# A change to a kernel

A Trainium2 kernel in raw Bass. Each change is traced through the code before it is run; then its result is given, and at the end why.

## The inputs

From the reference program:

~~~python
kernel_name = 'mk_gnn_ffn_d1_gnn_r8_b538a9'
_drawn_inputs = setup_inputs
def setup_inputs(seed: int=0):
    np.random.seed(seed)
    _w = jnp.asarray
    def _rec_inputs():
        import jax
        import jax.numpy as jnp
        _gk = jax.random.key(seed)
        x = -6.415e-05 + 1 * jax.random.normal(jax.random.fold_in(_gk, 1), (2500, 512), jnp.float32)
        src = jax.random.randint(jax.random.fold_in(_gk, 2), (80000,), 0, 2500, jnp.int32)
        dst = jax.random.randint(jax.random.fold_in(_gk, 3), (80000,), 0, 2500, jnp.int32)
        _o = jnp.argsort(dst, stable=True)
        src = src[_o]
        dst = dst[_o]
        return (x, src, dst)
    x, src, dst = _rec_inputs()
    def _L0_gnn_setup():
        import jax, jax.numpy as jnp
        import numpy as np
        N_NODES = 2500
        key = jax.random.key(seed)
        ks = jax.random.split(key, 6)
        d = 512
        E = 80000
        x = jax.random.normal(ks[0], (N_NODES, d), dtype=jnp.float32)
        edge_index = jax.random.randint(ks[1], (2, E), 0, N_NODES, dtype=jnp.int64)
        s = 1.0 / np.sqrt(d)
        W1 = jax.random.uniform(ks[2], (d, d), jnp.float32, -s, s)
        b1 = jax.random.uniform(ks[3], (d,), jnp.float32, -s, s)
        W2 = jax.random.uniform(ks[4], (d, d), jnp.float32, -s, s)
        b2 = jax.random.uniform(ks[5], (d,), jnp.float32, -s, s)
        return {'x': x, 'edge_index': edge_index, 'W1': W1, 'b1': b1, 'W2': W2, 'b2': b2}
    _L0_gnn_all = _L0_gnn_setup()
    _L0_gnn_in = {k: v for k, v in _L0_gnn_all.items() if k in ('W1', 'b1', 'W2', 'b2')}
    del _L0_gnn_all
    def _L0_ffn_setup():
        import jax, jax.numpy as jnp
        import numpy as np
        B, L, D, H, E, K = (8, 1024, 512, 256, 8, 2)
        SCALE = 0.02
        key = jax.random.key(seed)
        ks = jax.random.split(key, 6)
        return {'x': jax.random.normal(ks[0], (B, L, D), dtype=jnp.float32), 'Wg': jax.random.normal(ks[1], (D, E), dtype=jnp.float32) * SCALE, 'W1': jax.random.normal(ks[2], (E, D, H), dtype=jnp.float32) * SCALE, 'b1': jax.random.normal(ks[3], (E, H), dtype=jnp.float32) * SCALE, 'W2': jax.random.normal(ks[4], (E, H, D), dtype=jnp.float32) * SCALE, 'b2': jax.random.normal(ks[5], (E, D), dtype=jnp.float32) * SCALE}
    _L0_ffn_all = _L0_ffn_setup()
    _L0_ffn_in = {k: v for k, v in _L0_ffn_all.items() if k in ('Wg', 'W1', 'b1', 'W2', 'b2')}
    del _L0_ffn_all
    return {'x': x, 'src': src, 'dst': dst, 'L0_gnn_W1': _L0_gnn_in['W1'], 'L0_gnn_b1': _L0_gnn_in['b1'], 'L0_gnn_W2': _L0_gnn_in['W2'], 'L0_gnn_b2': _L0_gnn_in['b2'], 'L0_ffn_Wg': _L0_ffn_in['Wg'], 'L0_ffn_W1': _L0_ffn_in['W1'], 'L0_ffn_b1': _L0_ffn_in['b1'], 'L0_ffn_W2': _L0_ffn_in['W2'], 'L0_ffn_b2': _L0_ffn_in['b2']}
def setup_inputs(seed=0):
    import zlib
    import numpy as np
    out = dict(_drawn_inputs(seed))
    spreads = {}
    factors = {'L0_gnn_b1': 8.0, 'L0_gnn_b2': 3.601, 'L0_ffn_b1': 36.336, 'L0_ffn_b2': 6.562}
    for name, (base, spread) in spreads.items():
        noise = np.random.default_rng([zlib.crc32(name.encode()), seed]).standard_normal(out[name].shape)
        drawn = base * np.exp(spread * noise) if base else spread * noise
        out[name] = jnp.asarray(drawn.astype(out[name].dtype))
    for name, factor in factors.items():
        out[name] = (out[name] * factor).astype(out[name].dtype)
    return out
~~~

## The kernel

This version passes the check below. Parts that the changes do not touch are left out, as marked.

~~~python
from contextlib import ExitStack
import concourse.bass as bass
from concourse import mybir
F32 = mybir.dt.float32
F32R = mybir.dt.float32r
F16 = mybir.dt.float16
BF16 = mybir.dt.bfloat16
I32 = mybir.dt.int32
U32 = mybir.dt.uint32
ALU = mybir.AluOpType
ACT = mybir.ActivationFunctionType
AX = mybir.AxisListType
N, D, E = 2500, 512, 80000
P = 125
T = N // P
KC = D // 128
CH = 128
NCH = E // CH
CPP = NCH // P
W = 20
NW = N // W
MW = W * T
HW = W // 2
MH = MW // 2
KS = 4
SL = 2 * KS
FULL = 255
ROWS = 640
G = 5
GN = N // G
WG = NW // G
PARTS = 5
WP = WG // PARTS
TP = T // PARTS
LOOK = 3
RING = 4
NE, H, HC = 8, 256, 2
B = 256
NB = (2 * N + NE * (B - 1)) // B
MOST = -(-N // B)
SPREAD = 8
NT = 2 * (NB + 1)
PAD = 256
SCALE = 32768.0
XB = 3
CUTS = (slice(0, 112), slice(112, P))
FAR = -1.0e4
EPS = 1e-5
ROUND = 12582912.0
def gnn_moe(nc, x, src, dst, gW1, gb1, gW2, gb2, Wg, eW1, eb1, eW2, eb2, out):
    ctx = ExitStack()
    with ctx:
        def sem(name):
            return ctx.enter_context(nc.semaphore(name))
        def allocator(stack):
            return lambda name, shape, dt: stack.enter_context(nc.sbuf_tensor(name, shape, dt))
        edge_rows = nc.dram_tensor("edge_rows", [ROWS, 2 * CH], F32).ap()
        spans_d = nc.dram_tensor("spans_d", [2, NCH], F32).ap()
        xt_d = nc.dram_tensor("xt_d", [N, D], F32).ap()
        range_d = nc.dram_tensor("range_d", [1, 2 * NW + 1], I32).ap()
        counts_d = nc.dram_tensor("counts_d", [2, 128, T, N], BF16).ap()
# ... lines 62 to 73 left out
        sb = allocator(graph)
# ... lines 75 to 90 left out
        hot_key = sb("hot_key", [128, RING, SL, MH], F16)
        hot_lo = sb("hot_lo", [128, RING, SL, 128], F16)
# ... lines 93 to 103 left out
        sb = allocator(early)
# ... lines 105 to 131 left out
        sb = allocator(late)
# ... lines 133 to 144 left out
        sb = allocator(ffn)
# ... lines 146 to 151 left out
                at_tile = allocator(spread)("at_tile", [P, 2 * T, NT], F16)
# ... lines 153 to 156 left out
        eb1_col = sb("eb1_col", [128, NE * HC], F32)
        token_i = sb("token_i", [128, NT], I32)
        expert_i = sb("expert_i", [1, NB], I32)
        end_i = sb("end_i", [1, NE], I32)
        chosen = sb("chosen", [P, 2, T, NE], F32)
        shifted = sb("shifted", [P, T, NE], F32)
        total = sb("total", [P, T], F32)
# ... lines 164 to 166 left out
        share_pair = sb("share_pair", [P, 2, 2 * T, 2], F16)
        lane = sb("lane", [128, NT], F32)
# ... lines 169 to 175 left out
        sb = allocator(route)
        before = sb("before", [P, P], F16)
# ... lines 178 to 187 left out
        picked = sb("picked", [P, 2, T, NE], F32)
        dest = sb("dest", [P, 2 * T], F32)
        dest_tile = sb("dest_tile", [P, 2 * T], F32)
        dest_tile16 = sb("dest_tile16", [P, 2 * T], F16)
        dest_row = sb("dest_row", [P, 2 * T], F16)
        iota_128 = sb("iota_128", [P, 128], F16)
        iota_nt = sb("iota_nt", [P, NT], F16)
        iota_n = sb("iota_n", [P, 2, T], F16)
        iota_p = sb("iota_p", [P, 1], F32)
        iota_k = sb("iota_k", [1, NB], F32)
        ends_before = sb("ends_before", [1, NB, NE], F32)
        expert_f = sb("expert_f", [1, NB], F32)
        route.close()
        work = ExitStack()
        sb = allocator(work)
# ... lines 203 to 207 left out
        token_part = allocator(parts)("token_part", [P, 2 * T, 2, NT], F16)
# ... lines 209 to 214 left out
        psum = ctx.enter_context(nc.psum_tensor("psum", [128, 8, 512], F32))
        WIN, AGG, SM = 0, 2, 6
        names = (
# ... lines 218 to 224 left out
            "spare_out x2_landed route_tables chosen_ready ranked slots_known at_tile_ready parts_ready spread_ready spread_done tokens_ready "
            "shifted_ready exp_ready score_parts score_spread targets_ready "
            "ew_in_a ew_in_b w_hi_ready w_lo_ready eb_in b2_in_a b2_in_b xg_in_a xg_in_b xg_in_c x_now_ready turned xT_hi_ready xT_ready up_done "
            "gelu_ready he_ready down_done y0_taken y1_taken y_scaled y_out_a y_out_b").split()
        S = {n: sem(n) for n in names}
        block = ctx.enter_context(nc.Block())
        x_tiles = x.rearrange("(p t) d -> p t d", t=T)
# ... lines 232 to 236 left out
        y_out = [S["y_out_a"], S["y_out_b"]]
        b2_in = [S["b2_in_a"], S["b2_in_b"]]
        def stepper(eng, s):
            count = [0]
            def step(ins):
                ins.then_inc(s, 1)
                count[0] += 1
                eng.wait_ge(s, count[0])
            return step
        def mlp1_chunks(part):
            return {0: (0, 1), 1: (2, 3)}.get(part, ())
        def mlp2_tiles(part):
            return {3: (0, 1), 4: (2, 3)}.get(part, ())
        @block.sync
        def _(sp):
# ... lines 252 to 297 left out
            def store(g, tiles):
                for q in tiles:
                    n = 4 * g + q
                    rows = slice(n * P, (n + 1) * P)
                    sp.wait_ge(S["xt_ready"], n + 1)
                    for cut in CUTS:
                        sp.dma_start(out[rows, :][cut], x2[cut, q % 2]).then_inc(x2_out[q % 2], 16)
                        sp.dma_start(xt_d[rows, :][cut], xt[cut, q]).then_inc(x2_out[q % 2], 16)
            def group_counts(n, g):
                return counts[:, g % 2], counts_d[n, :, :, g * GN:(g + 1) * GN]
            def load_expert(e):
                if e >= 2:
                    sp.wait_ge(S["w_hi_ready"], e - 1)
                    sp.wait_ge(S["w_lo_ready"], e - 1)
                sp.dma_start(w_raw[:, e % 2, 0].rearrange("p (k h) -> p k h", k=KC),
                             eW1[e].rearrange("(k p) h -> p k h", p=128)).then_inc(ew_in[e % 2], 16)
                sp.dma_start(w_raw[:, e % 2, 1].rearrange("p (k h) -> p k h", k=HC),
                             eW2[e].rearrange("(k p) h -> p k h", p=128)).then_inc(ew_in[e % 2], 16)
            sp.dma_start(out[N:N + PAD, :], x[0:PAD, :]).then_inc(S["spare_out"], 16)
            for it in range(G + 3):
                if 0 <= it - 3:
# ... lines 319 to 338 left out
                sp.wait_ge(x2_out[b], 64 * 2 * G)
            sp.wait_ge(S["spare_out"], 16)
            sp.sem_inc(S["x2_landed"], 1)
            for e in range(3, NE):
                if e == 4:
                    sp.wait_ge(S["gate_done"], T)
                    sp.dma_start(eb1_col[:], eb1.rearrange("e (k p) -> p (e k)", p=128), allow_slow_non_contiguous=True).then_inc(S["eb_in"], 16)
                load_expert(e)
            sp.wait_ge(S["slots_known"], 1)
            sp.wait_ge(S["spread_done"], 1)
            for k in range(NB):
                expert = sp.value_load(expert_i[0:1, k:k + 1], min_val=0, max_val=NE - 1)
                if k >= 2:
                    sp.wait_ge(S["y0_taken"], k)
                    sp.wait_ge(S["y1_taken"], k)
                sp.dma_start(b2_now[:, k % 2], eb2[bass.ds(expert, 1), :].broadcast_to([128, D])).then_inc(b2_in[k % 2], 16)
            for b in range(2):
                sp.wait_ge(y_out[b], 32 * ((NB + 1 - b) // 2))
        @block.gpsimd
        def _(pool):
# ... lines 359 to 385 left out
            pool.iota(iota_lo[:], pattern=[[1, 128]], base=0, channel_multiplier=0, **small)
            pool.iota(win_base[:], pattern=[[MH, 2], [MW, NW]], base=0, channel_multiplier=0, **small).then_inc(S["tables"], 1)
            def low_parts(a, b):
                for t in range(a, b):
                    pool.wait_ge(S["xn_hi_ready"], t + 1)
                    pool.tensor_tensor(xn_lo[:, t], xn[:, t % 2], xn_hi[:, t], ALU.subtract).then_inc(S["xn_lo_ready"], 1)
# ... lines 392 to 399 left out
            for n, (hi, lo, s) in enumerate(((W1_hi, W1_lo, S["w1_in"]), (W2_hi, W2_lo, S["w2_in"]))):
                pool.wait_ge(s, 16)
                step(pool.tensor_copy(hi[:], W_raw[:]))
                pool.tensor_tensor(lo[:], W_raw[:], hi[:].bitcast(F32), ALU.subtract).then_inc(S["w_split"], 1)
            def split_low(e):
                pool.wait_ge(ew_in[e % 2], 32 * (e // 2 + 1))
                pool.wait_ge(S["w_hi_ready"], e + 1)
                pool.tensor_tensor(w1_lo[e][:], w_raw[:, e % 2, 0].rearrange("p (k h) -> p k h", k=KC), w1_hi[e][:].bitcast(F32), ALU.subtract)
                pool.tensor_tensor(w2_lo[e][:], w_raw[:, e % 2, 1].rearrange("p (k h) -> p k h", k=HC), w2_hi[e][:].bitcast(F32), ALU.subtract)\
                    .then_inc(S["w_lo_ready"], 1)
# ... lines 410 to 425 left out
            pool.wait_ge(S["gate_done"], T)
            pool.iota(iota_128[:], pattern=[[1, 128]], base=0, channel_multiplier=0, **small)
            pool.iota(iota_nt[:], pattern=[[1, NT]], base=0, channel_multiplier=0, **small)
            pool.iota(iota_n[:], pattern=[[0, 2], [1, T]], base=0, channel_multiplier=0, **small)
            pool.iota(iota_p[:], pattern=[[0, 1]], base=1, channel_multiplier=1, **small)
            pool.iota(lane[:].rearrange("p (k i) -> p k i", i=2), pattern=[[0, NT // 2], [128, 2]], base=N + 1, channel_multiplier=1, **small)
            pool.iota(iota_k[:], pattern=[[1, NB]], base=0, channel_multiplier=0, **small)
            pool.memset(ones16[:], 1.0)
            pool.memset(before[:], 1.0)
# ... lines 435 to 437 left out
            pool.affine_select(out=goes_on[:], in_=goes_on[:], compare_op=ALU.is_gt, fill=0.0, base=0,
                               pattern=[[0, NE], [1, T]], channel_multiplier=0).then_inc(S["route_tables"], 1)
            def gather(k):
                if k >= XB:
                    pool.wait_ge(S["x_now_ready"], k - XB + 1)
                for i in range(2):
                    pool.indirect_dma_start(out=xg[:, k % XB, i], out_offset=None, in_=xt_d[:, :],
                                            in_offset=bass.IndirectOffsetOnAxis(ap=token_i[:, 2 * k + i:2 * k + i + 1], axis=0),
                                            bounds_check=N - 1).then_inc(xg_in[k % XB], 16)
            def add_rows(k):
                if k >= 1:
                    pool.wait_ge(y_out[(k - 1) % 2], 32 * ((k - 1) // 2 + 1))
                for i in range(2):
                    pool.wait_ge(S["y_scaled"], 2 * k + i + 1)
                    pool.indirect_dma_start(out=out[:, :], in_=y[:, k % 2, i], in_offset=None,
                                            out_offset=bass.IndirectOffsetOnAxis(ap=target_i[:, 2 * k + i:2 * k + i + 1], axis=0),
                                            bounds_check=N + PAD - 1, compute_op=ALU.add).then_inc(y_out[k % 2], 16)
            for e in range(3, NE - 2):
                split_low(e)
            pool.wait_ge(S["tokens_ready"], 1)
            for k in range(XB):
                gather(k)
            for k in range(NB):
                if k == 0:
                    pool.wait_ge(S["targets_ready"], 1)
                if k + XB <= NB:
                    gather(k + XB)
                if k in (0, 1):
                    split_low(NE - 2 + k)
                add_rows(k)
        @block.scalar
        def _(act):
            step = stepper(act, S["act_step"])
            for n, (raw, s) in enumerate(((gW1, S["w1_in"]), (gW2, S["w2_in"]))):
# ... lines 472 to 474 left out
                if n == 0:
                    act.dma_start(Wg_sb[:], Wg.rearrange("(k p) e -> p k e", p=128)).then_inc(S["small_in"], 16)
                    act.dma_start(b1_col[:], gb1.rearrange("(k p) -> p k", p=128), allow_slow_non_contiguous=True).then_inc(S["small_in"], 16)
                    act.dma_start(b2_row[:], gb2.rearrange("(o n) -> o n", o=1).broadcast_to([P, D])).then_inc(S["small_in"], 16)
                    act.wait_ge(S["tables"], 2)
                    for t in range(T):
# ... lines 481 to 488 left out
            def load_residual(g, q):
                n = 4 * g + q
                if n >= 2:
                    act.wait_ge(S["x2_ready"], n - 1)
                for cut in CUTS:
                    act.dma_start(x_res[cut, q % 2], x[n * P:(n + 1) * P, :][cut]).then_inc(res_in[q % 2], 16)
            def std2s(g, tiles):
                for q in tiles:
                    act.wait_ge(S["x2_ready"], 4 * g + q + 1)
                    act.activation(ln2[:, q % 2, 8:9], ln2[:, q % 2, 7:8], ACT.Sqrt, bias=eps_t[0:P, 0:1])\
                       .then_inc(S["std2_ready"], 1)
                    if q < 2:
                        load_residual(g, q + 2)
            def gate_rows(g, tiles):
                for q in tiles:
                    n = 4 * g + q
                    act.wait_ge(S["xt_turned"], n + 1)
                    if q == 0 and g + 1 < G:
                        act.wait_ge(S["h1_split"], 4 * (g + 2))
                    if q >= 2:
                        act.wait_ge(S["gate_done"], n - 1)
                    act.activation(h1[:, q % 2], psum[:, SM + q % 2, 0:KC * P], ACT.Copy).then_inc(S["xt_T_ready"], 1)
            def split_high(e):
                act.wait_ge(ew_in[e % 2], 32 * (e // 2 + 1))
                act.activation(w1_hi[e][:], w_raw[:, e % 2, 0].rearrange("p (k h) -> p k h", k=KC), ACT.Copy)
                act.activation(w2_hi[e][:], w_raw[:, e % 2, 1].rearrange("p (k h) -> p k h", k=HC), ACT.Copy).then_inc(S["w_hi_ready"], 1)
            for it in range(G + 3):
                g = it - 2
                for part in range(PARTS):
# ... lines 518 to 533 left out
                    for j in range(WP):
                        if it < G:
                            w = WG * it + WP * part + j
                            act.wait_ge(S["win_done"], w + 1)
                            if part == 0 and j == 0 and it >= 2:
                                act.wait_ge(S["agg_done"], it - 1)
# ... lines 540 to 567 left out
            split_high(4)
            act.wait_ge(S["at_tile_ready"], 1)
            act.activation(token_part[:, :, 0], at_tile[:], ACT.Copy, scale=iota_p[:]).then_inc(S["parts_ready"], 1)
            split_high(5)
            split_high(6)
            def turned_high(k):
                for i in range(2):
                    act.wait_ge(S["turned"], 2 * k + i + 1)
                    act.activation(xT_hi[:, :, i * 128:(i + 1) * 128], psum[:, i].rearrange("p (c n) -> p c n", c=KC), ACT.Copy)\
                       .then_inc(S["xT_hi_ready"], 1)
            def take_block(k):
                act.wait_ge(xg_in[k % XB], 32 * (k // XB + 1))
                if k >= 1:
                    act.wait_ge(S["turned"], 2 * k)
                act.activation(x_now[:], xg[:, k % XB], ACT.Copy).then_inc(S["x_now_ready"], 1)
            take_block(0)
            turned_high(0)
            take_block(1)
            act.wait_ge(S["score_spread"], 1)
            split_high(7)
            act.wait_ge(S["eb_in"], 16)
            act.wait_ge(S["slots_known"], 1)
            act.wait_ge(S["targets_ready"], 1)
            for k in range(NB):
                expert = act.value_load(expert_i[0:1, k:k + 1], min_val=0, max_val=NE - 1)
                for m in range(HC):
                    act.wait_ge(S["up_done"], HC * k + m + 1)
                    if k >= 1:
                        act.wait_ge(S["he_ready"], HC * (k - 1) + m + 1)
                    act.activation(he[:, m], psum[:, 2 + m, 0:B], ACT.Gelu, bias=eb1_col[:, bass.ds(expert * HC + m, 1)])\
                       .then_inc(S["gelu_ready"], 1)
                turned_high(k + 1)
                if k + 2 <= NB:
                    take_block(k + 2)
                for i, taken in enumerate((S["y0_taken"], S["y1_taken"])):
                    act.wait_ge(taken, k + 2)
                    act.activation(y[:, k % 2, i], y[:, k % 2, i], ACT.Copy, scale=slot_score[:, 2 * k + i:2 * k + i + 1])\
                       .then_inc(S["y_scaled"], 1)
        @block.vector
        def _(dve):
# ... lines 608 to 617 left out
            step(dve.scalar_tensor_tensor(edge_a[:], lo_part, -float(T), src_v, ALU.mult, ALU.add))
            dve.scalar_tensor_tensor(key_part, dst_v, float(T), edge_a[:], ALU.mult, ALU.add).then_inc(S["keys_ready"], 1)
            def normalise(t):
                dve.wait_ge(x_in_sems[t % 4], 32 * (t // 4 + 1))
                step(dve.bn_stats(stat1[:, t], x_in[:, t % 4]))
                dve.bn_aggr(mv1[:, t], stat1[:, t]).then_inc(S["stats_ready"], 1)
            def normalise_end(t):
                dve.wait_ge(S["std_ready"], t + 1)
                step(dve.reciprocal(rstd1[:, t:t + 1], std1[:, t:t + 1]))
                if t >= 2:
                    dve.wait_ge(S["xn_lo_ready"], t - 1)
                ins = dve.tensor_scalar(xn[:, t % 2], x_in[:, t % 4], mv1[:, t, 0:1], rstd1[:, t:t + 1],
                                        ALU.subtract, ALU.mult)
                ins.then_inc(S["xn_ready"], 1)
# ... lines 632 to 650 left out
            def take_rows(k):
                at = 256 * (k % 2)
                keys = psum[:, AGG + k // 2, at:at + NW].rearrange("p (w o) -> p w o", o=1)
                lows = psum[:, AGG + k // 2, at + 128:at + 128 + NW].rearrange("p (w o) -> p w o", o=1)
                base = win_base[:, k // KS].rearrange("p (w o) -> p w o", o=1)
                dve.tensor_tensor(key_w[:, :, k], keys.broadcast_to([128, NW, 2]), base.broadcast_to([128, NW, 2]), ALU.subtract)
                dve.tensor_copy(lo_w[:, :, k], lows.broadcast_to([128, NW, 2])).then_inc(S["rows_used"], 1)
# ... lines 658 to 713 left out
            def one_hots(w):
                if w >= RING:
                    dve.wait_ge(S["win_done"], w - RING + 1)
                for hot, iota, value, width in ((hot_key, iota_key, key_w, MH), (hot_lo, iota_lo, lo_w, 128)):
                    shape = [128, SL, width // 2, 2]
                    ins = dve.tensor_tensor(hot[:, w % RING].rearrange("p s (n two) -> p s n two", two=2),
                                            iota[:].rearrange("p (o n two) -> p o n two", o=1, two=2).broadcast_to(shape),
                                            value[:, w].rearrange("p s (o two) -> p s o two", o=1).broadcast_to(shape),
                                            ALU.is_equal)
                ins.then_inc(S["hot_ready"], 1)
            def split_sums(g):
                if g == 0:
                    dve.wait_ge(S["w_split"], 2)
                for c in range(KC):
                    dve.wait_ge(S["hT_hi_ready"], 4 * g + c + 1)
                    dve.tensor_tensor(hT_lo[:, c], psum[:, AGG + c, 0:GN], hT_hi[:, c].bitcast(F32), ALU.subtract)\
                       .then_inc(S["hT_ready"], 1)
            def residual(g, q):
                n = 4 * g + q
                dve.wait_ge(S["mlp2_done"], n + 1)
                dve.wait_ge(S["res_sum"], n + 1)
                if n >= 2:
                    dve.wait_ge(x2_out[q % 2], 64 * (2 * g + q // 2))
                step(dve.tensor_tensor(x2[:, q % 2], psum[0:P, SM + q % 2, :], x_res[:, q % 2], ALU.add))
                step(dve.bn_stats(ln2[:, q % 2, 0:6], x2[:, q % 2]))
                dve.bn_aggr(ln2[:, q % 2, 6:8], ln2[:, q % 2, 0:6]).then_inc(S["x2_ready"], 1)
            def residual_end(g, q):
                n = 4 * g + q
                dve.wait_ge(S["std2_ready"], n + 1)
                if g >= 1:
                    dve.wait_ge(S["xt_turned"], n - 3)
                step(dve.reciprocal(ln2[:, q % 2, 9:10], ln2[:, q % 2, 8:9]))
                dve.tensor_scalar(xt[:, q], x2[:, q % 2], ln2[:, q % 2, 6:7], ln2[:, q % 2, 9:10],
                                  ALU.subtract, ALU.mult).then_inc(S["xt_ready"], 1)
# ... lines 748 to 784 left out
            def over(ap, shape):
                return ap.broadcast_to(shape)
# ... lines 787 to 816 left out
            step(dve.tensor_reduce(dest[:], picked[:].rearrange("p c n e -> p (c n) e"), AX.X, ALU.add))
            step(dve.tensor_scalar(dest_tile[:], dest[:], 1.0 / 128, -0.5 + 0.5 / 128, ALU.mult, ALU.add))
            step(dve.tensor_scalar(dest_tile[:], dest_tile[:], ROUND, ROUND, ALU.add, ALU.subtract))
            dve.tensor_copy(dest_tile16[:], dest_tile[:])
            step(dve.scalar_tensor_tensor(dest_row[:], dest_tile[:], -128.0, dest[:], ALU.mult, ALU.add))
            (dve.tensor_tensor(at_tile[:], iota_nt[:].rearrange("p (o s) -> p o s", o=1).broadcast_to([P, 2 * T, NT]),
                                   dest_tile16[:].rearrange("p (n o) -> p n o", o=1).broadcast_to([P, 2 * T, NT]), ALU.is_equal)
                 .then_inc(S["at_tile_ready"], 1))
            dve.wait_ge(S["at_tile_ready"], 1)
            dve.tensor_tensor(token_part[:, :, 1], at_tile[:],
                              iota_n[:].rearrange("p c (n o) -> p (c n) o", o=1).broadcast_to([P, 2 * T, NT]), ALU.mult)\
               .then_inc(S["parts_ready"], 1)
            for n in range(0, 2 * T, SPREAD):
                dve.tensor_tensor(at_row[:, n:n + SPREAD], iota_128[:].rearrange("p (o s) -> p o s", o=1).broadcast_to([P, SPREAD, 128]),
                                  dest_row[:, n:n + SPREAD].rearrange("p (n o) -> p n o", o=1).broadcast_to([P, SPREAD, 128]),
                                  ALU.is_equal).then_inc(S["spread_ready"], 1)
            step(dve.tensor_tensor(ends_before[:], block_end[0:1].rearrange("p (o e) -> p o e", o=1).broadcast_to([1, NB, NE]),
                                   iota_k[:].rearrange("p (k o) -> p k o", o=1).broadcast_to([1, NB, NE]), ALU.is_le))
            step(dve.tensor_reduce(expert_f[:], ends_before[:], AX.X, ALU.add))
            dve.tensor_scalar(expert_i[:], expert_f[:], float(NE - 1), None, ALU.min)
            dve.tensor_copy(end_i[:], block_end[0:1]).then_inc(S["slots_known"], 1)
            dve.wait_ge(S["spread_done"], 1)
            step(dve.tensor_copy(token_low[:], psum[:, 2, 0:NT]))
# ... lines 840 to 850 left out
            shares = share_up[:].rearrange("p c (n o) -> p (c n) o", o=1).broadcast_to([P, 2 * T, 2])
            step(dve.tensor_copy(share_pair[:, 0], shares))
            step(dve.tensor_tensor(share_pair[:, 1], shares, share_pair[:, 0], ALU.subtract))
            pairs = [P, 2 * T, NT // 2, 2]
            for h in range(2):
                dve.tensor_tensor(token_part[:, :, h].rearrange("p n (s two) -> p n s two", two=2),
                                  at_tile[:].rearrange("p n (s two) -> p n s two", two=2),
                                  share_pair[:, h].rearrange("p n (o two) -> p n o two", o=1).broadcast_to(pairs), ALU.mult)\
                   .then_inc(S["score_parts"], 1)
            step(dve.scalar_tensor_tensor(empty[:], token_f[:], 0.0, lane[:], ALU.is_equal, ALU.mult))
            step(dve.scalar_tensor_tensor(target_i[:], token_f[:], -1.0, empty[:], ALU.add, ALU.add))
            def turned_low(k):
                for i in range(2):
                    dve.wait_ge(S["xT_hi_ready"], 2 * k + i + 1)
                    part = slice(i * 128, (i + 1) * 128)
                    dve.tensor_tensor(xT_lo[:, :, part], psum[:, i].rearrange("p (c n) -> p c n", c=KC),
                                      xT_hi[:, :, part].bitcast(F32), ALU.subtract).then_inc(S["xT_ready"], 1)
            turned_low(0)
            dve.wait_ge(S["score_spread"], 1)
            step(dve.tensor_scalar(score_low[:], psum[:, 6, NT:2 * NT], 1.0 / SCALE, None, ALU.mult))
            dve.scalar_tensor_tensor(slot_score[:], psum[:, 6, 0:NT], 1.0 / SCALE, score_low[:], ALU.mult, ALU.add)\
               .then_inc(S["targets_ready"], 1)
            dve.sem_inc(S["y0_taken"], 1)
            dve.sem_inc(S["y1_taken"], 1)
            for k in range(NB):
                for m in range(HC):
                    dve.wait_ge(S["gelu_ready"], HC * k + m + 1)
                    if k >= 1:
                        dve.wait_ge(S["down_done"], 2 * k)
                    step(dve.tensor_copy(he_hi[:, m], he[:, m]))
                    dve.tensor_tensor(he_lo[:, m], he[:, m], he_hi[:, m].bitcast(F32), ALU.subtract).then_inc(S["he_ready"], 1)
                turned_low(k + 1)
                dve.wait_ge(b2_in[k % 2], 16 * (k // 2 + 1))
                if k >= 2:
                    dve.wait_ge(y_out[k % 2], 32 * (k // 2))
                for i, taken in enumerate((S["y0_taken"], S["y1_taken"])):
                    dve.wait_ge(S["down_done"], 2 * k + i + 1)
                    dve.tensor_tensor(y[:, k % 2, i], psum[:, 4 + i], b2_now[:, k % 2], ALU.add).then_inc(taken, 1)
        @block.tensor
        def _(pe):
            mm = pe.matmul
            pe.wait_ge(S["tables"], 2)
            pe.wait_ge(S["gathered"], 16 * SL)
            for k in range(SL):
                at = 256 * (k % 2)
# ... lines 896 to 898 left out
            pe.wait_ge(S["flaws_ready"], 1)
            mm(psum[0:1, SM, 0:1], flaw[:, 0:1], ones[:], start=True, stop=True).then_inc(S["flaws_done"], 1)
            pe.wait_ge(S["range_in"], 16)
            flag = pe.value_load(range_row[0:1, 2 * NW:], min_val=0, max_val=1)
            with pe.If(flag > 0):
                pe.wait_ge(S["rows_used"], SL)
                for n, (v, j) in enumerate((v, j) for v in range(2) for j in range(CPP)):
                    ins = pe.transpose(psum[:, AGG + n // 4, 128 * (n % 4):128 * (n % 4) + P], edge_rows_sb[:, j, v], ident[0:P, 0:P])
# ... lines 907 to 912 left out
                with pe.Fori(0, NW) as w:
# ... lines 914 to 917 left out
                    with pe.Fori(start, end) as c:
                        n = pe.snap(visit, min_val=0, max_val=NW * NCH)
                        pe.wait_ge(S["gen_ready"], n + 1)
                        mm(bank, gen_lo[:], gen_key[:], start=False, stop=False).then_inc(S["gen_free"], 1)
                        pe.reg_add(visit, visit, 1)
                    mm(psum[0:127, WIN, 0:MW], self_row[:, 128:255], self_cols[:], start=False, stop=True)\
                      .then_inc(S["gen_win"], 1)
            def window(w, j):
                free = {0: w, 1: w - 1}.get(j, w - 1)
                if free > 0:
                    pe.wait_ge(S["counts_ready"], free)
                pe.wait_ge(S["hot_ready"], w + 1)
                mm(psum[:, WIN + j % 2, 0:MW], self_row[:, 127 - w:255 - w], self_cols[:], start=True, stop=False)
                for k in range(SL):
                    a = k // KS
                    ins = mm(psum[:, WIN + j % 2, a * MH:(a + 1) * MH], hot_lo[:, w % RING, k], hot_key[:, w % RING, k],
                             start=False, stop=(k == SL - 1))
                ins.then_inc(S["win_done"], 1)
            def sums(g, part):
                if part == 0:
                    pe.wait_ge(S["counts_final"], g + 1)
                    if g >= 1:
                        pe.wait_ge(S["hT_ready"], 4 * g)
                for t in range(TP * part, TP * part + TP):
                    if g == 0:
                        pe.wait_ge(S["xn_hi_ready"], t + 1)
                        pe.wait_ge(S["xn_lo_ready"], t + 1)
                    for n, half in enumerate((xn_hi, xn_lo)):
                        for c in range(KC):
                            ins = mm(psum[:, AGG + c, 0:GN], half[:, t, c * 128:(c + 1) * 128], counts[0:P, g % 2, t],
                                     start=(t == 0 and n == 0), stop=(t == T - 1 and n == 1))
                if part == PARTS - 1:
                    ins.then_inc(S["agg_main"], 1)
                    with pe.If(flag > 0):
                        pe.wait_ge(S["rest_in"], 16 * (g + 1))
                        for t in range(T):
                            for half in (xn_hi, xn_lo):
                                for c in range(KC):
                                    mm(psum[:, AGG + c, 0:GN], half[:, t, c * 128:(c + 1) * 128], counts[0:P, g % 2, t],
                                       start=False, stop=(t == T - 1 and half is xn_lo), skip_group_check=True)
                    mm(psum[0:127, AGG + KC - 1, 0:MW], self_row[:, 128:255], self_cols[:], start=False, stop=True,
                       skip_group_check=True).then_inc(S["agg_done"], 1)
            def mlp1(g, m):
                if m == 0:
# ... lines 962 to 1002 left out
            def gate(g, tiles):
                for q in tiles:
                    n = 4 * g + q
                    pe.wait_ge(S["xt_T_ready"], n + 1)
                    for c in range(KC):
                        ins = mm(psum[0:P, SM + q % 2, 0:NE], h1[:, q % 2, c * P:(c + 1) * P], Wg_sb[:, c],
                                 start=(c == 0), stop=(c == KC - 1))
                    ins.then_inc(S["gate_done"], 1)
# ... lines 1011 to 1035 left out
            mm(psum[0:P, 0, 0:T * NE], before[:], choices, start=True, stop=True)
            mm(psum[0:P, 1, 0:T * NE], ones16[:], choices, start=True, stop=True).then_inc(S["ranked"], 1)
            pe.wait_ge(S["parts_ready"], 2)
            for n in range(2 * T):
                if n % SPREAD == 0:
                    pe.wait_ge(S["spread_ready"], n // SPREAD + 1)
                ins = mm(psum[:, 2, 0:2 * NT], at_row[:, n], token_part[:, n].rearrange("p a s -> p (a s)"),
                         start=(n == 0), stop=(n == 2 * T - 1))
            ins.then_inc(S["spread_done"], 1)
            def turn(k):
                pe.wait_ge(S["x_now_ready"], k + 1)
                for i in range(2):
                    for c in range(KC):
                        ins = pe.transpose(psum[:, i, c * 128:(c + 1) * 128], x_now[:, i, c * 128:(c + 1) * 128], ident[:])
                    ins.then_inc(S["turned"], 1)
            turn(0)
            pe.wait_ge(S["score_parts"], 2)
            for n in range(2 * T):
                ins = mm(psum[:, 6, 0:2 * NT], at_row[:, n], token_part[:, n].rearrange("p a s -> p (a s)"),
                         start=(n == 0), stop=(n == 2 * T - 1))
            ins.then_inc(S["score_spread"], 1)
            pe.wait_ge(S["tokens_ready"], 1)
            pe.wait_ge(S["slots_known"], 1)
            start = 0
            for e in range(NE):
                end = pe.value_load(end_i[0:1, e:e + 1], min_val=1, max_val=NB)
                pe.wait_ge(S["w_lo_ready"], e + 1)
                with pe.Fori(start, end) as k:
# ... lines 1064 to 1074 left out
                    for m in range(HC):
                        pe.wait_ge(S["he_ready"], k * 2 + (m + 1))
                        for i in range(2):
                            if m == 0:
                                pe.wait_ge((S["y0_taken"], S["y1_taken"])[i], k + 1)
                            for n, (h_, w_) in enumerate(trio):
                                ins = mm(psum[:, 4 + i, :], h_[:, m, i * 128:(i + 1) * 128], w_[e][:, m],
                                         start=(m == 0 and n == 0), stop=(m == HC - 1 and n == 2))
                            if m == HC - 1:
                                ins.then_inc(S["down_done"], 1)
                start = end
            with pe.If(start < NB):
# ... lines 1087 to 1094 left out
                    pe.sem_inc(S["down_done"], 2)
_INS = ["x", "src", "dst", "L0_gnn_W1", "L0_gnn_b1", "L0_gnn_W2", "L0_gnn_b2",
        "L0_ffn_Wg", "L0_ffn_W1", "L0_ffn_b1", "L0_ffn_W2", "L0_ffn_b2"]
def kernel(**inputs):
# ... lines 1099 to 1103 left out
    for name in _INS:
        a = _np.ascontiguousarray(inputs[name])
        arrays[f"in_{name}"] = a
        args.append(nc.dram_tensor(f"in_{name}", a.shape, mybir.dt.from_np(a.dtype), kind="ExternalInput").ap())
    args.append(nc.dram_tensor("out_x", (N + PAD, D), F32, kind="ExternalOutput").ap())
# ... lines 1109 to 1112 left out
~~~

## The check

Each version is built for the chip and then run in the instruction-level simulator with its race detector on. The run must end, and the outputs must be finite and agree with the reference within bounds. A version can fail by a data race, a semaphore race, a deadlock, NaN or inf, wrong values, a read of memory that it has not written, or a refusal by the build. The simulator fills memory that was never written with NaN and refuses most reads of bytes that still belong to an earlier tile. The race detector takes semaphore waits and drains, with what follows from them, as order. Queue order serves between TensorE's matmuls and transposes, except in the row-tile case below; on another engine it does not order a compute instruction's write after an earlier compute instruction's read, whatever the distance. It also counts as data races, when nothing orders them, two engines on one PSUM bank and 32-partition quadrant, reads included; two matmuls from different row tiles of one tiling mode into one bank and quadrant; and two Pool instructions in which different Q7 cores both read or both write the same 16 partitions, the cores being counted from each operand's start partition. A wait on an engine's compute instruction covers its earlier compute instructions. Most reads of SBUF or PSUM bytes last written under another tensor's name are refused, padding included.

## Change 1, to the kernel above

~~~diff
--- before.py
+++ after.py
@@ -40,7 +40,7 @@
 MOST = -(-N // B)
 SPREAD = 8
 NT = 2 * (NB + 1)
-PAD = 256
+PAD = 512
 SCALE = 32768.0
 XB = 3
 CUTS = (slice(0, 112), slice(112, P))
@@ -157,6 +157,10 @@
         eb1_col = sb("eb1_col", [128, NE * HC], F32)
         token_i = sb("token_i", [128, NT], I32)
         expert_i = sb("expert_i", [1, NB], I32)
+        landed_i = sb("landed_i", [1, NB], I32)
+        expert_f = sb("expert_f", [1, NB], F32)
+        changes = sb("changes", [1, NB], F32)
+        landed_before = sb("landed_before", [1, NB + 1], F32)
         end_i = sb("end_i", [1, NE], I32)
         chosen = sb("chosen", [P, 2, T, NE], F32)
         shifted = sb("shifted", [P, T, NE], F32)
@@ -188,15 +192,14 @@
         picked = sb("picked", [P, 2, T, NE], F32)
         dest = sb("dest", [P, 2 * T], F32)
         dest_tile = sb("dest_tile", [P, 2 * T], F32)
-        dest_tile16 = sb("dest_tile16", [P, 2 * T], F16)
-        dest_row = sb("dest_row", [P, 2 * T], F16)
+        dest_tile16 = sb("dest_tile16", [P, 2 * T, 2], F16)
+        dest_row = sb("dest_row", [P, 2 * T, 2], F16)
         iota_128 = sb("iota_128", [P, 128], F16)
         iota_nt = sb("iota_nt", [P, NT], F16)
-        iota_n = sb("iota_n", [P, 2, T], F16)
+        iota_n = sb("iota_n", [P, 2, T, 2], F16)
         iota_p = sb("iota_p", [P, 1], F32)
         iota_k = sb("iota_k", [1, NB], F32)
         ends_before = sb("ends_before", [1, NB, NE], F32)
-        expert_f = sb("expert_f", [1, NB], F32)
         route.close()
         work = ExitStack()
         sb = allocator(work)
@@ -225,7 +228,7 @@
             "spare_out x2_landed route_tables chosen_ready ranked slots_known at_tile_ready parts_ready spread_ready spread_done tokens_ready "
             "shifted_ready exp_ready score_parts score_spread targets_ready "
             "ew_in_a ew_in_b w_hi_ready w_lo_ready eb_in b2_in_a b2_in_b xg_in_a xg_in_b xg_in_c x_now_ready turned xT_hi_ready xT_ready up_done "
-            "gelu_ready he_ready down_done y0_taken y1_taken y_scaled y_out_a y_out_b").split()
+            "gelu_ready he_ready down_done y0_taken y1_taken y_scaled waits_known rows_free y_out_a y_out_b").split()
         S = {n: sem(n) for n in names}
         block = ctx.enter_context(nc.Block())
         x_tiles = x.rearrange("(p t) d -> p t d", t=T)
@@ -339,7 +342,7 @@
                 sp.wait_ge(x2_out[b], 64 * 2 * G)
             sp.wait_ge(S["spare_out"], 16)
             sp.sem_inc(S["x2_landed"], 1)
-            for e in range(3, NE):
+            for e in range(3, NE - 1):
                 if e == 4:
                     sp.wait_ge(S["gate_done"], T)
                     sp.dma_start(eb1_col[:], eb1.rearrange("e (k p) -> p (e k)", p=128), allow_slow_non_contiguous=True).then_inc(S["eb_in"], 16)
@@ -352,6 +355,18 @@
                     sp.wait_ge(S["y0_taken"], k)
                     sp.wait_ge(S["y1_taken"], k)
                 sp.dma_start(b2_now[:, k % 2], eb2[bass.ds(expert, 1), :].broadcast_to([128, D])).then_inc(b2_in[k % 2], 16)
+                if k == 3:
+                    sp.wait_ge(S["waits_known"], 1)
+                if k >= 2:
+                    sp.wait_ge(y_out[k % 2], 32 * (k // 2))
+                if k in (1, 2):
+                    sp.wait_ge(y_out[(k - 1) % 2], 32)
+                elif k >= 3:
+                    landed = sp.value_load(landed_i[0:1, k:k + 1], min_val=32, max_val=32 * NB)
+                    sp.wait_ge(y_out[(k - 1) % 2], landed)
+                sp.sem_inc(S["rows_free"], 1)
+                if k == 2:
+                    load_expert(NE - 1)
             for b in range(2):
                 sp.wait_ge(y_out[b], 32 * ((NB + 1 - b) // 2))
         @block.gpsimd
@@ -426,9 +441,11 @@
             pool.wait_ge(S["gate_done"], T)
             pool.iota(iota_128[:], pattern=[[1, 128]], base=0, channel_multiplier=0, **small)
             pool.iota(iota_nt[:], pattern=[[1, NT]], base=0, channel_multiplier=0, **small)
-            pool.iota(iota_n[:], pattern=[[0, 2], [1, T]], base=0, channel_multiplier=0, **small)
+            pool.iota(iota_n[:], pattern=[[0, 2], [1, T], [0, 2]], base=0, channel_multiplier=0, **small)
             pool.iota(iota_p[:], pattern=[[0, 1]], base=1, channel_multiplier=1, **small)
-            pool.iota(lane[:].rearrange("p (k i) -> p k i", i=2), pattern=[[0, NT // 2], [128, 2]], base=N + 1, channel_multiplier=1, **small)
+            pool.iota(lane[:].rearrange("p (k i) -> p k i", i=4), pattern=[[0, NT // 4], [128, 4]], base=N + 1, channel_multiplier=1, **small)
+            pool.iota(landed_before[:].rearrange("p (k two) -> p k two", two=2), pattern=[[32, (NB + 1) // 2], [0, 2]], base=0,
+                      channel_multiplier=0, **small)
             pool.iota(iota_k[:], pattern=[[1, NB]], base=0, channel_multiplier=0, **small)
             pool.memset(ones16[:], 1.0)
             pool.memset(before[:], 1.0)
@@ -445,15 +462,12 @@
                                             in_offset=bass.IndirectOffsetOnAxis(ap=token_i[:, 2 * k + i:2 * k + i + 1], axis=0),
                                             bounds_check=N - 1).then_inc(xg_in[k % XB], 16)
             def add_rows(k):
-                if k >= 1:
-                    pool.wait_ge(y_out[(k - 1) % 2], 32 * ((k - 1) // 2 + 1))
+                pool.wait_ge(S["rows_free"], k + 1)
                 for i in range(2):
                     pool.wait_ge(S["y_scaled"], 2 * k + i + 1)
                     pool.indirect_dma_start(out=out[:, :], in_=y[:, k % 2, i], in_offset=None,
                                             out_offset=bass.IndirectOffsetOnAxis(ap=target_i[:, 2 * k + i:2 * k + i + 1], axis=0),
                                             bounds_check=N + PAD - 1, compute_op=ALU.add).then_inc(y_out[k % 2], 16)
-            for e in range(3, NE - 2):
-                split_low(e)
             pool.wait_ge(S["tokens_ready"], 1)
             for k in range(XB):
                 gather(k)
@@ -462,8 +476,8 @@
                     pool.wait_ge(S["targets_ready"], 1)
                 if k + XB <= NB:
                     gather(k + XB)
-                if k in (0, 1):
-                    split_low(NE - 2 + k)
+                for e in {0: (3, 4), 1: (5,), 3: (6,), 5: (7,)}.get(k, ()):
+                    split_low(e)
                 add_rows(k)
         @block.scalar
         def _(act):
@@ -568,8 +582,6 @@
             split_high(4)
             act.wait_ge(S["at_tile_ready"], 1)
             act.activation(token_part[:, :, 0], at_tile[:], ACT.Copy, scale=iota_p[:]).then_inc(S["parts_ready"], 1)
-            split_high(5)
-            split_high(6)
             def turned_high(k):
                 for i in range(2):
                     act.wait_ge(S["turned"], 2 * k + i + 1)
@@ -583,8 +595,7 @@
             take_block(0)
             turned_high(0)
             take_block(1)
-            act.wait_ge(S["score_spread"], 1)
-            split_high(7)
+            split_high(5)
             act.wait_ge(S["eb_in"], 16)
             act.wait_ge(S["slots_known"], 1)
             act.wait_ge(S["targets_ready"], 1)
@@ -599,6 +610,8 @@
                 turned_high(k + 1)
                 if k + 2 <= NB:
                     take_block(k + 2)
+                if k in (1, 4):
+                    split_high(6 + k // 4)
                 for i, taken in enumerate((S["y0_taken"], S["y1_taken"])):
                     act.wait_ge(taken, k + 2)
                     act.activation(y[:, k % 2, i], y[:, k % 2, i], ACT.Copy, scale=slot_score[:, 2 * k + i:2 * k + i + 1])\
@@ -817,23 +830,30 @@
             step(dve.tensor_reduce(dest[:], picked[:].rearrange("p c n e -> p (c n) e"), AX.X, ALU.add))
             step(dve.tensor_scalar(dest_tile[:], dest[:], 1.0 / 128, -0.5 + 0.5 / 128, ALU.mult, ALU.add))
             step(dve.tensor_scalar(dest_tile[:], dest_tile[:], ROUND, ROUND, ALU.add, ALU.subtract))
-            dve.tensor_copy(dest_tile16[:], dest_tile[:])
-            step(dve.scalar_tensor_tensor(dest_row[:], dest_tile[:], -128.0, dest[:], ALU.mult, ALU.add))
-            (dve.tensor_tensor(at_tile[:], iota_nt[:].rearrange("p (o s) -> p o s", o=1).broadcast_to([P, 2 * T, NT]),
-                                   dest_tile16[:].rearrange("p (n o) -> p n o", o=1).broadcast_to([P, 2 * T, NT]), ALU.is_equal)
-                 .then_inc(S["at_tile_ready"], 1))
+            def twice(ap):
+                return ap.rearrange("p (n o) -> p n o", o=1).broadcast_to([P, 2 * T, 2])
+            def pairs(ap):
+                return ap.rearrange("p n (s two) -> p n s two", two=2)
+            def row_pairs(ap, rows):
+                return ap.rearrange("p (o s two) -> p o s two", o=1, two=2).broadcast_to([P, rows, ap.shape[-1] // 2, 2])
+            def pair_over(ap, rows, width):
+                return ap.rearrange("p n (o two) -> p n o two", o=1).broadcast_to([P, rows, width // 2, 2])
+            dve.tensor_copy(dest_tile16[:], twice(dest_tile[:]))
+            step(dve.scalar_tensor_tensor(dest_row[:], twice(dest_tile[:]), -128.0, twice(dest[:]), ALU.mult, ALU.add))
+            dve.tensor_tensor(pairs(at_tile[:]), row_pairs(iota_nt[:], 2 * T), pair_over(dest_tile16[:], 2 * T, NT),
+                              ALU.is_equal).then_inc(S["at_tile_ready"], 1)
             dve.wait_ge(S["at_tile_ready"], 1)
-            dve.tensor_tensor(token_part[:, :, 1], at_tile[:],
-                              iota_n[:].rearrange("p c (n o) -> p (c n) o", o=1).broadcast_to([P, 2 * T, NT]), ALU.mult)\
+            dve.tensor_tensor(pairs(token_part[:, :, 1]), pairs(at_tile[:]),
+                              pair_over(iota_n[:].rearrange("p c n two -> p (c n) two"), 2 * T, NT), ALU.mult)\
                .then_inc(S["parts_ready"], 1)
             for n in range(0, 2 * T, SPREAD):
-                dve.tensor_tensor(at_row[:, n:n + SPREAD], iota_128[:].rearrange("p (o s) -> p o s", o=1).broadcast_to([P, SPREAD, 128]),
-                                  dest_row[:, n:n + SPREAD].rearrange("p (n o) -> p n o", o=1).broadcast_to([P, SPREAD, 128]),
-                                  ALU.is_equal).then_inc(S["spread_ready"], 1)
+                dve.tensor_tensor(pairs(at_row[:, n:n + SPREAD]), row_pairs(iota_128[:], SPREAD),
+                                  pair_over(dest_row[:, n:n + SPREAD], SPREAD, 128), ALU.is_equal).then_inc(S["spread_ready"], 1)
             step(dve.tensor_tensor(ends_before[:], block_end[0:1].rearrange("p (o e) -> p o e", o=1).broadcast_to([1, NB, NE]),
                                    iota_k[:].rearrange("p (k o) -> p k o", o=1).broadcast_to([1, NB, NE]), ALU.is_le))
             step(dve.tensor_reduce(expert_f[:], ends_before[:], AX.X, ALU.add))
-            dve.tensor_scalar(expert_i[:], expert_f[:], float(NE - 1), None, ALU.min)
+            step(dve.tensor_scalar(expert_f[:], expert_f[:], float(NE - 1), None, ALU.min))
+            dve.tensor_copy(expert_i[:], expert_f[:])
             dve.tensor_copy(end_i[:], block_end[0:1]).then_inc(S["slots_known"], 1)
             dve.wait_ge(S["spread_done"], 1)
             step(dve.tensor_copy(token_low[:], psum[:, 2, 0:NT]))
@@ -851,12 +871,12 @@
             shares = share_up[:].rearrange("p c (n o) -> p (c n) o", o=1).broadcast_to([P, 2 * T, 2])
             step(dve.tensor_copy(share_pair[:, 0], shares))
             step(dve.tensor_tensor(share_pair[:, 1], shares, share_pair[:, 0], ALU.subtract))
-            pairs = [P, 2 * T, NT // 2, 2]
             for h in range(2):
-                dve.tensor_tensor(token_part[:, :, h].rearrange("p n (s two) -> p n s two", two=2),
-                                  at_tile[:].rearrange("p n (s two) -> p n s two", two=2),
-                                  share_pair[:, h].rearrange("p n (o two) -> p n o two", o=1).broadcast_to(pairs), ALU.mult)\
+                dve.tensor_tensor(pairs(token_part[:, :, h]), pairs(at_tile[:]), pair_over(share_pair[:, h], 2 * T, NT), ALU.mult)\
                    .then_inc(S["score_parts"], 1)
+            step(dve.tensor_tensor(changes[:, 1:NB], expert_f[:, 1:NB], expert_f[:, 0:NB - 1], ALU.not_equal))
+            dve.scalar_tensor_tensor(landed_i[:, 1:NB], changes[:, 1:NB], 32.0, landed_before[:, 0:NB - 1], ALU.mult, ALU.add)\
+               .then_inc(S["waits_known"], 1)
             step(dve.scalar_tensor_tensor(empty[:], token_f[:], 0.0, lane[:], ALU.is_equal, ALU.mult))
             step(dve.scalar_tensor_tensor(target_i[:], token_f[:], -1.0, empty[:], ALU.add, ALU.add))
             def turned_low(k):
@@ -927,12 +947,12 @@
                 if free > 0:
                     pe.wait_ge(S["counts_ready"], free)
                 pe.wait_ge(S["hot_ready"], w + 1)
-                mm(psum[:, WIN + j % 2, 0:MW], self_row[:, 127 - w:255 - w], self_cols[:], start=True, stop=False)
                 for k in range(SL):
                     a = k // KS
-                    ins = mm(psum[:, WIN + j % 2, a * MH:(a + 1) * MH], hot_lo[:, w % RING, k], hot_key[:, w % RING, k],
-                             start=False, stop=(k == SL - 1))
-                ins.then_inc(S["win_done"], 1)
+                    mm(psum[:, WIN + j % 2, a * MH:(a + 1) * MH], hot_lo[:, w % RING, k], hot_key[:, w % RING, k],
+                       start=(k == 0), stop=False)
+                mm(psum[:, WIN + j % 2, 0:MW:T + 1], self_row[:, 127 - w:255 - w], self_cols[:, 0:MW:T + 1],
+                   start=False, stop=True).then_inc(S["win_done"], 1)
             def sums(g, part):
                 if part == 0:
                     pe.wait_ge(S["counts_final"], g + 1)
@@ -1048,12 +1068,12 @@
                     for c in range(KC):
                         ins = pe.transpose(psum[:, i, c * 128:(c + 1) * 128], x_now[:, i, c * 128:(c + 1) * 128], ident[:])
                     ins.then_inc(S["turned"], 1)
-            turn(0)
             pe.wait_ge(S["score_parts"], 2)
             for n in range(2 * T):
                 ins = mm(psum[:, 6, 0:2 * NT], at_row[:, n], token_part[:, n].rearrange("p a s -> p (a s)"),
                          start=(n == 0), stop=(n == 2 * T - 1))
             ins.then_inc(S["score_spread"], 1)
+            turn(0)
             pe.wait_ge(S["tokens_ready"], 1)
             pe.wait_ge(S["slots_known"], 1)
             start = 0
~~~

### Trace

1. The hunks in order.
- `PAD` goes from 256 to 512. This touches `out`, the spare rows and `bounds_check`.
- New `landed_i`, `changes`, `landed_before`; `expert_f` moves out of the `route` stack.
- `dest_tile16`, `dest_row`, `iota_n` gain a last dim of 2.
- Semaphores `waits_known` and `rows_free` are added.
- SP loads experts 3..6 up front and expert 7 at k=2; it now waits on `y_out` and increments `rows_free`.
- Pool: new iotas, `add_rows` waits on `rows_free`, and `split_low` of 3..7 moves into the block loop.
- ACT: `split_high` of 5, 6, 7 moves, and a `score_spread` wait goes away.
- DVE: the routing operations run over pairs, and `landed_i` is computed.
- PE: the self-loop matmul of `window` goes last with 20 columns, and `turn(0)` moves behind the score matmuls.

2. Sizes. NB = (5000 + 2040)//256 = 27 and NT = 56. With i=4, `lane` has 14 groups of 4. An empty slot of column s, partition p gets target N + 1 + 128(s%4) + p - 1, at most N + 511, inside `N + PAD - 1`. The source `x[0:PAD]` has 512 of 2500 rows. `out_x` is declared with `N + PAD`, so it grows too. The SBUF additions are a few hundred bytes per partition. The total cannot be formed because allocations are left out.

3. `landed_i`. `landed_before[j]` = 32*(j//2) for j = 0..27, and 14*2 = 28 entries fill the tensor. For block k, `landed_i[k]` = 32*((k-1)//2), plus 32 where the expert changes. k=3: 32 or 64. k=14: 192 or 224. k=26: 384 or 416. All lie within min 32 and max 864. With a change, the wait demands both DMAs of block k-1. Without one, it demands only block k-3.

4. Can two accumulating DMAs in flight hit one row? The Trainium skill's DMA page says that an accumulate reads its destination and writes it later, so another access in between is lost. Before `rows_free` k+1, SP waits `y_out[k % 2]` >= 32*(k//2), which covers block k-2. So only k-1 and k overlap, and only within one expert. A token appears once per expert, so real rows differ. Empty slots use s%4 in {0,1} for even k and {2,3} for odd k, so spare rows differ too; this is what 512 rows buy. Trailing blocks are clamped to expert 7 and follow the same rule. k=1 and k=2 wait fully for the block before. Values and order hold.

5. Can increments of two blocks satisfy one `y_out` wait? Block k shares its semaphore with k-2. Block k is issued only after 32*(k//2) has arrived. At most one block's 32 is outstanding per semaphore, and each wait names a full multiple. The DVE wait `y_out[k % 2], 32 * (k // 2)` still guards the slot of `y` against the block k-2 read.

6. Who writes `landed_i` before SP reads it? DVE steps `changes`, then increments `waits_known`, and SP waits for that at k=3 before its first `value_load` of it. `landed_before` comes from Pool ahead of the `route_tables` increment, with `iota_nt` and `iota_k`. `expert_f` is read late, after `work` may reuse the route bytes, but it now has its own storage outside `route`. `expert_i` is copied after a step on the `min`, ahead of `slots_known`.

7. Do the weights deadlock? Prologue: `load_expert(4)` needs three highs and three lows; the low splits of 0..2 sit in left-out lines. `load_expert(5)` needs `w_lo_ready` 4, from Pool k=0. That needs `targets_ready` and `x_now_ready` 1. The first comes from DVE after `score_spread` and `turned_low(0)`, which need PE's score matmuls, `turn(0)` and ACT's `turned_high(0)`. None of these needs SP's later work. `eb1_col` is issued before `load_expert(4)`. Pool `split_low(4)` needs `split_high(4)`, already queued before `take_block(0)`. ACT `split_high(5)` then gets its 96.

8. In the loop: `load_expert(6)` needs five and five, met by Pool k=0; ACT k=1 takes it at 128. Pool k=1 runs `split_low(5)` and then `add_rows(1)`. SP k=2 waits for `y_out` 32 and 32, then `load_expert(7)` needs six and six, which are present. Pool k=3 `split_low(6)` needs `w_hi_ready` 7 from ACT k=1. ACT k=4 gets 128 on slot 1; Pool k=5 needs `w_hi_ready` 8 from that, placed before the scaling of block 4. PE must reach block 4 first, so that block's expert must be at most 6, and block 2's at most 5. About 625 assignments per expert make three blocks each, so blocks 0..4 belong to experts 0 and 1 on such inputs.

9. SP's loop delays b2 loads. Block k+1's b2 follows `rows_free` k+1, which may wait for `add_rows(k-1)`. That needs y of block k-1 and `rows_free` k, both earlier. `gather(k+2)` in front of it needs `x_now_ready` k, that is `take_block(k-1)`, done in ACT's k-3 trip. There is no cycle at k=3, 14 or 26.

10. The lost `score_spread` wait on ACT: does `split_high` overwrite bytes of `at_tile` or `token_part`? `take_block(1)` waits `turned` 2, and `turn(0)` now follows the score matmuls on PE. TensorE matmuls complete in program order by the skill's TensorE page, so `split_high(5)` and later are behind `score_spread`. `xT_hi` writes are also later than before. The ones of `he` stay behind `targets_ready`. `turn(0)` uses banks 0 and 1, the scores bank 6; the token sums in bank 2 are unaffected.

11. DVE shapes. `at_tile` as pairs is [125,40,28,2]; `dest_tile16` [125,40,2] goes to [125,40,1,2] and broadcasts to match. `at_row` pieces are [125,8,64,2]. `iota_n` as (c n) two is [125,40,2] with equal pair values. `dest_tile16`'s copy has no increment of its own, but the step on `dest_row` behind it covers it. The old list `pairs` is gone with its users.

12. `window`. Columns 0:400:21 are 20 columns, 0 to 399. The self edge of node 20w+i has key 20i+i = 21i and row w, which fits, provided the left-out `self_cols` is zero elsewhere. k=0 starts in columns 0:200. The skill's PSUM page states that this clears the bits of the whole bank on the written quadrants, so k=4 without start overwrites columns 200:400 and k=5..7 add. All 400 columns are written before the self matmul adds. Does the group check object to k=4 opening the other half, or to the stop on 20 columns? The start covers the same 2 KiB zero region, and the earlier form also stopped on only half its columns. The skill does not describe the group check, so a small doubt stays.

13. Weighing: no fault is found. The riskiest new access is the scatter-add of block k beside k-1, closed by `sp.wait_ge(y_out[(k - 1) % 2], landed)` on an expert change and by the four-way `lane` otherwise. Leftover risks are the half-bank start and unseen allocation. The forecast is a pass.

Verdict before the run: it passes the check (chance of passing: 82 in 100).

### Result

The version passed the check. It also gave the right result on a Trainium2 chip.

## Why change 1 passed

A near version deadlocked:

~~~text
DeadlockException: Deadlock detected!
simulate(): machine quiescent with 7 timeline(s) still parked — deadlock:
  Core 0: SP waits for PL, PL waits for SP.
  The program has branches, so an instruction said to be still to come may never run.
  Core 0: SP is stuck at I-378 (DMACopy, kernel.py:315): w_lo_ready (Sem196) is 5 and must be >= 6. PL I-1379 (TensorTensor, kernel.py:421) would add 1, but comes 11 instructions after I-1361, where PL is stuck; 2 more instructions would add to it.
[cut]
~~~

From that version to this one:

~~~diff
--- before.py
+++ after.py
@@ -343,5 +343,5 @@
             sp.wait_ge(S["spare_out"], 16)
             sp.sem_inc(S["x2_landed"], 1)
-            for e in range(3, NE):
+            for e in range(3, NE - 1):
                 if e == 4:
                     sp.wait_ge(S["gate_done"], T)
@@ -366,4 +366,6 @@
                     sp.wait_ge(y_out[(k - 1) % 2], landed)
                 sp.sem_inc(S["rows_free"], 1)
+                if k == 2:
+                    load_expert(NE - 1)
             for b in range(2):
                 sp.wait_ge(y_out[b], 32 * ((NB + 1 - b) // 2))
@@ -475,5 +477,5 @@
                 if k + XB <= NB:
                     gather(k + XB)
-                for e in {0: (3, 4), 1: (5,), 2: (6,), 3: (7,)}.get(k, ()):
+                for e in {0: (3, 4), 1: (5,), 3: (6,), 5: (7,)}.get(k, ()):
                     split_low(e)
                 add_rows(k)
@@ -609,6 +611,6 @@
                 if k + 2 <= NB:
                     take_block(k + 2)
-                if k in (1, 2):
-                    split_high(5 + k)
+                if k in (1, 4):
+                    split_high(6 + k // 4)
                 for i, taken in enumerate((S["y0_taken"], S["y1_taken"])):
                     act.wait_ge(taken, k + 2)
~~~

The place most likely to break was the weight ring against the new `rows_free` handshake. `load_expert(e)` waits for `w_lo_ready` >= e-1, and the low splits now sit between Pool's `add_rows` calls, which wait for SP.

In the near version, SP ran `for e in range(3, NE)` before its block loop. `load_expert(7)` needs `w_lo_ready` 6, so it needs `split_low(5)`, which Pool runs in trip k=1, behind `add_rows(0)`. That call waits for `rows_free` 1, which SP adds only inside its block loop. The message fits: SP is stuck with `w_lo_ready` 5 (splits 0..4 done), I-1379 would add the sixth, and two more (experts 6 and 7) follow. Pool's own wait at I-1361 is cut, but the code fixes it: counting 11 instructions back from the last subtract of `split_low(5)`, over its two waits, `gather(4)` and the two adds of `add_rows(0)`, lands on the `rows_free` wait.

This version stops the prologue at `range(3, NE - 1)`. `load_expert(6)` needs 5, and `{0: (3, 4), ...}` supplies that before `add_rows(0)`. `load_expert(NE - 1)` follows `sp.sem_inc(S["rows_free"], 1)` at k == 2, where SP has already waited for 32 on both `y_out` semaphores. Block 1's adds have therefore landed, and `split_low(5)` lies ahead of them on Pool.

The rule comes from the code's waits and the message: no engine may wait for work queued behind something it must itself release later.

The trace in hindsight. The forecast was right. Steps 7 and 8 decided it: load 6 needs five and five, met by Pool k=0, and load 7 comes after block 1's adds, with six and six present. One detail of step 1 is false: only `split_low` of 3..5 moves into the block loop, while those of 6 and 7 were already in it, at k=0 and 1, and move to k=3 and 5. Nothing later rests on it. Step 12's doubt about the group check with the half-bank start is settled by the pass, and the result was also right on the chip; step 2's unseen allocation fits. Step 7 rests on left-out lines for the splits of experts 0..2, and step 12 on left-out lines for `self_cols`. Step 8's limit, block 2's expert at most 5 and block 4's at most 6, was met on these inputs.

To carry over. When a change makes one engine release another's loop trips while also waiting for work placed inside those trips, list for each wait the trip that supplies its count, and check that every release before that trip is issued ahead of the wait.
